# A change to a kernel

A Trainium2 kernel in raw Bass. Each change is traced through the code before it is run; then its result is given, and at the end why.

## The inputs

From the reference program:

~~~python
kernel_name = 'mk_seq_postln_d2_jaxref_r8_927d2f'
~~~

The reference program's inputs, by name, type and shape:

~~~text
L0_attn_x: float32 [4, 512, 256]
L0_attn_wq: float32 [256, 2048]
L0_attn_w_down: float32 [256, 128]
L0_attn_w_up: float32 [128, 4096]
L0_attn_wo: float32 [2048, 256]
L0_ffn_W_router: float32 [256, 8]
L0_ffn_W_gate: float32 [256, 688]
L0_ffn_W_up: float32 [256, 688]
L0_ffn_W_down: float32 [688, 256]
L0_ffn_sA_gate: float32 [256, 8]
L0_ffn_sB_gate: float32 [8, 688]
L0_ffn_sA_up: float32 [256, 8]
L0_ffn_sB_up: float32 [8, 688]
L0_ffn_sA_down: float32 [688, 8]
L0_ffn_sB_down: float32 [8, 256]
L0_ffn_A_gate: float32 [8, 256, 8]
L0_ffn_B_gate: float32 [8, 8, 688]
L0_ffn_A_up: float32 [8, 256, 8]
L0_ffn_B_up: float32 [8, 8, 688]
L0_ffn_A_down: float32 [8, 688, 8]
L0_ffn_B_down: float32 [8, 8, 256]
L0_ffn_expert_bias: float32 [8]
L1_attn_Wq: float32 [256, 2048]
L1_attn_Wk: float32 [256, 2048]
L1_attn_Wv: float32 [256, 2048]
L1_attn_Wo: float32 [2048, 256]
L1_attn_bo: float32 [256]
L1_ffn_gate_w: float32 [64, 256]
L1_ffn_w_gate: float32 [64, 256, 176]
L1_ffn_w_up: float32 [64, 256, 176]
L1_ffn_w_down: float32 [64, 176, 256]
L1_ffn_sw_gate: float32 [256, 352]
L1_ffn_sw_up: float32 [256, 352]
L1_ffn_sw_down: float32 [352, 256]
~~~

## The kernel

This version passes the check below. Parts that the changes do not touch are left out, as marked.

~~~python
from contextlib import ExitStack
import numpy as np
import concourse.bass as bass
from concourse import mybir
ALU = mybir.AluOpType
ACT = mybir.ActivationFunctionType
AX_X = mybir.AxisListType.X
F32 = mybir.dt.float32
F32R = mybir.dt.float32r
BF16 = mybir.dt.bfloat16
U32 = mybir.dt.uint32
P = 128
BATCH, T, D = 4, 512, 256
# ... lines 14 to 21 left out
F0, E0, R0 = 688, 8, 8
NL = (1 + E0) * R0
NA = E0 + 2 * NL
NX, NB = 80, 104
# ... lines 26 to 44 left out
def program(nc, io, out):
    ctx = ExitStack()
    with ctx:
# ... lines 48 to 54 left out
        def place(name, kb, shape, dt=F32):
            with ExitStack() as stack:
                if kb:
                    stack.enter_context(nc.sbuf_tensor(name + "_below", [P, int(kb * 256)], F32))
                return stack.enter_context(nc.sbuf_tensor(name, shape, dt))
# ... lines 60 to 63 left out
        ebias = place("ebias", 17.5, [P, E0])
# ... lines 65 to 71 left out
        wq_in = place("wq_in", 80, [P, KD, 2 * DH])
        wk_in = place("wk_in", 82, [P, 2 * DH])
        wq = [place(f"wq{h}", 83 + 2 * h, [P, KD, 2 * DH], F32R) for h in range(2)]
        wk = [place(f"wk{h}", 87 + h, [P, 2 * DH], F32R) for h in range(2)]
        U = place("U", 89, [P, HEADS, D])
        U_low = place("U_low", 89, [P, HEADS, D], F32R)
        U_high = place("U_high", 174, [P, HEADS, D], F32R)
        qT = place("qT", 105, [P, 2, BATCH, T])
        kT = place("kT", 121, [P, 2, BATCH, T])
        prod = [[place(f"prod{i}{j}", 137 + 8 * i + 4 * j, [P, 2, T]) for j in range(2)] for i in range(2)]
        nm = place("nm", 153.25, [P, 2, TPB])
        rs = place("rs", 153.5, [P, 2, TPB])
        rinv = place("rinv", 153.75, [P, 2, TPB])
        wd_in = place("wd_in", 154, [P, KD, DH])
        wd = [place(f"wd{h}", 155 + h, [P, KD, DH], F32R) for h in range(2)]
        wv = place("wv", 157, [P, HEADS, DH])
        wvT = place("wvT", 191, [P, HEADS, DH])
        wo = place("wo", 174, [P, HEADS, D])
        identr = place("identr", 207, [P, P], F32R)
        probs = [place(f"probs{i}", 154 + 5 * i, [P, 10 * P]) for i in range(2)]
        pT = place("pT", 164, [P, TPB - 1, T], F32R)
        pT_low = place("pT_low", 191, [P, TPB - 1, T], F32R)
        pT_end = place("pT_end", 207, [P, P])
# ... lines 95 to 101 stand in the diff
        dn_high = [place(f"dn_high{j}", at, [M0, FT0 // 2, D + NL], F32R) for j, at in enumerate((198.6875, 150))]
        ldn = place("ldn", 140, [NL, D])
        gu = [place(f"gu{h}", 20 + 11 * h, [P, KD, 2, F0], F32R) for h in range(2)]
        lb_wide = place("lb_wide", 42, [P, 2, F0], F32R)
        lb_rest = place("lb_rest", 47.5, [NB, 2, F0], F32R)
        la = [place(f"la{h}", 53 + 1.25 * h, [P, KD, NA], F32R) for h in range(2)]
        x1T = [[place(f"x1T{i}{h}", at + 4 * h, [P, KD, T], F32R) for h in range(2)] for i, at in enumerate((60, 102))]
        xaT_wide = place("xaT_wide", 68, [P, 2, T], F32R)
        xaT_rest = place("xaT_rest", 56, [NB, 2, T], F32R)
        gated = [place(f"gated{h}", 72 + 2 * h, [M0, T]) for h in range(2)]
        hidT = place("hidT", 76, [M0, FT0, T])
        hid_low = place("hid_low", 76, [M0, FT0, T], F32R)
        hid_high = [place(f"hid_high{j}", at, [M0, 2, T], F32R) for j, at in enumerate((170, 186, 154))]
        haT = place("haT", 88, [NL, T])
        xa = place("xa", 90, [P, TPB, 2 * NX])
        ha = place("ha", 92.5, [P, TPB, NL])
        x1s = place("x1s", 94, [P, TPB, D])
        stat = place("stat", 19.25, [P, TPB, 6])
        meanvar = place("meanvar", 19.375, [P, TPB, 2])
        vareps = place("vareps", 19.5, [P, TPB])
        rstd = place("rstd", 19.625, [P, TPB])
        sig = place("sig", 99, [P, TPB, E0])
        biased = place("biased", 99.25, [P, TPB, E0])
# ... lines 125 to 127 left out
        one0 = place("one0", 100.25, [P, TPB, E0])
        one1 = place("one1", 100.5, [P, TPB, E0])
        picked = place("picked", 100.75, [P, TPB, E0])
        den = place("den", 101, [P, TPB])
        wexp = place("wexp", 101.25, [P, TPB, 1 + E0])
        wnext = place("wnext", 101.5, [P, TPB, 1 + E0])
# ... lines 134 to 144 left out
        wk3_later = [place(f"wk3_later{h}", at, [P, CHUNKS - 1, KD, CH], F32R) for h, at in enumerate((190, 98))]
        x2T = [[place(f"x2T{b}{h}", at + 4 * h, [P, KD, T], F32R) for h in range(2)] for b, at in enumerate((60, 20, 28, 36))]
# ... lines 147 to 161 left out
        x3T = [[place(f"x3T{i}{h}", a, [P, KD, T], F32R) for h, a in enumerate(at)]
               for i, at in enumerate(((100, 117), (109, 113), (32, 36), (48, 52)))]
        rows = [place(f"rows{i}", at, [P, TPB, ROW]) for i, at in enumerate((61, 56, 104, 40))]
# ... lines 165 to 184 left out
        same = place("same", 40, [P, GROUPS, P], F32R)
# ... lines 186 to 188 left out
        onehot = [place(f"onehot{h}", at, [P, TOK], F32R) for h, at in enumerate((32, 76))]
# ... lines 190 to 210 left out
        eg = [place(f"eg{i}", at, [P, 4, 2, 2, I1]) for i, at in enumerate(EXPERTS_AT)]
        ed = [place(f"ed{i}", at + 11, [IH, 4, 2, D]) for i, at in enumerate(EXPERTS_AT)]
# ... lines 213 to 216 left out
        ones = place("ones", 19, [P, 1])
# ... lines 218 to 222 left out
        wd_hi, wd_lo = sem("wd_hi"), sem("wd_lo")
        w0_hi, w0_lo, w0_first = wd_hi, wd_lo, 1
# ... lines 225 to 228 left out
        wv_turned, wvT_ready, u_ready, u_copied = sem("wv_turned"), sem("wvT_ready"), sem("u_ready"), sem("u_copied")
# ... lines 230 to 251 left out
        y_ready, y_scaled, y_summed, y_copied = sem("y_ready"), sem("y_scaled"), sem("y_summed"), sem("y_copied")
        idx_ready, idx_turned, same_ready, sidx_ready = sem("idx_ready"), sem("idx_turned"), sem("same_ready"), sem("sidx_ready")
        wslot_ready, scattered = sem("wslot_ready"), sem("scattered")
        sums_loaded = [wd_loaded, wvo_loaded, wq_loaded, wk_loaded]
        sums_loaded_first = (16, 32, 16 * PAIRS, 16 * PAIRS)
        out_done = sem("out_done")
        shift_ready = sem("shift_ready")
        onehot_ready, onehot_first = gw_turned, 1
        last_done, last_done_first = x3_ready, TILES
        y_rest_ready, y_rest_first = nmx4_ready, BATCH
        wq3_loaded, wk3_loaded, wv3_loaded, wo3_loaded = (
            sem("wq3_loaded"), sem("wk3_loaded"), sem("wv3_loaded"), sem("wo3_loaded"))
        wq3_ready, wk3_ready, wo3_ready = sem("wq3_ready"), sem("wk3_ready"), sem("wo3_ready")
        pool3, wv3_ready, x2_ones = sem("pool3"), sem("wv3_ready"), sem("x2_ones")
        x2_turned, x2Thi_ready, x2Tlo_ready = sem("x2_turned"), sem("x2Thi_ready"), sem("x2Tlo_ready")
        ks_stored = sem("ks_stored")
        q_ready, q_copied, qs_ready = sem("q_ready"), sem("q_copied"), sem("qs_ready")
        k_ready, khi_ready, klo_ready = sem("k_ready"), sem("khi_ready"), sem("klo_ready")
        g_ready, g_copied = sem("g_ready"), sem("g_copied")
        ksb_ready, kv_ready, kvhi_ready, kvlo_ready = (
            sem("ksb_ready"), sem("kv_ready"), sem("kvhi_ready"), sem("kvlo_ready"))
        qk_ready, norm_ready, kvo_ready = sem("qk_ready"), sem("norm_ready"), sem("kvo_ready")
        qt_ready, qnhi_ready, qnlo_ready, kvohi_ready, kvolo_ready = (
            sem("qt_ready"), sem("qnhi_ready"), sem("qnlo_ready"), sem("kvohi_ready"), sem("kvolo_ready"))
# ... lines 276 to 282 stand in the diff
        var_ready, rstd_ready = sem("var_ready"), sem("rstd_ready")
        x1_ready, x1_turned, x1hi_ready, x1lo_ready = sem("x1_ready"), sem("x1_turned"), sem("x1hi_ready"), sem("x1lo_ready")
        logits_ready, sig_ready, xa_ready, xa_turned = sem("logits_ready"), sem("sig_ready"), sem("xa_ready"), sem("xa_turned")
        xahi_ready, xalo_ready = sem("xahi_ready"), sem("xalo_ready")
        gate_ready, gated_ready, hid_ready = sem("gate_ready"), sem("gated_ready"), sem("hid_ready")
        down_ready, ha_ready, ha_turned, haT_ready, ffn_ready = (
            sem("down_ready"), sem("ha_ready"), sem("ha_turned"), sem("haT_ready"), sem("ffn_ready"))
        ffn_added = sem("ffn_added")
        wo3_hi, wo3_hi_first = chi_ready, BATCH
# ... lines 292 to 297 stand in the diff
        x_dram = io["L0_attn_x"].rearrange("b (i p) d -> b p i d", p=P)
        out_dram = out.rearrange("b (i p) d -> b p i d", p=P)
        wq_dram = io["L0_attn_wq"].rearrange("(k p) n -> p k n", p=P)
        wup_dram = io["L0_attn_w_up"].rearrange("p (h w d) -> p h w d", w=2, d=DH)
        wo_dram = io["L0_attn_wo"].rearrange("(h p) n -> p h n", p=DH)
        def gate_banks(b, m):
            return (5, 6) if m != 1 else (4, 7) if b < 2 else (2, 7)
        def x3_bank(b, k):
            return (1, 5)[k] if b < 2 else k
        def gate_buffer(b, m):
            return gated4[1 if b < 2 and m == 1 else 0]
        def shared_bank(b, h):
            return 7 if h else 4 if b < 2 else 2
        SCATTERED = GROUPS - 2
        last_banks = ((5, 6), (0, 1), (3, 4), (2, 7))
        down_dram = io["L1_ffn_w_down"].rearrange("x (p k) n -> p x (k n)", k=2)
        def wait_rows(engine, b):
            engine.wait_ge(rows_stored[b], rows_stored_first[b] + (48 if b == 0 else 32))
        def wait_gathered(engine, quarters):
            for q in quarters:
                engine.wait_ge(gathered[q], 16 * (GROUPS // 4))
        w0_pieces = [([h[:, k, w, :] for h in gu], gu_in[:, k, w, :]) for w in (1, 0) for k in range(KD)]
        w0_pieces.insert(2, ([h[:] for h in la], la_in[:]))
        w0_pieces.append(([lb_wide[0:64], lb_rest[0:64]], lb_in[0:64]))
# ... lines 322 to 325 left out
        def xa_bank(b):
            return 4 if b else 5
        OUT_TILES = (2, 3, 0, 1)
        def out_bank(i):
            return BW if i >= 2 else BO
        block = ctx.enter_context(nc.Block())
        @block.sync
        def _(sp):
            for b in range(BATCH):
                sp.dma_start(acc[:, b * TPB:(b + 1) * TPB, :], x_dram[b]).then_inc(x_in[b], 16)
            def load_pair(g):
                wait_past(sp, wq_lo, g)
                sp.dma_start(wq_in[:], wq_dram[:, :, bass.ds(g * (2 * DH), 2 * DH)]).then_inc(wq_loaded, 16)
                wait_past(sp, wk_lo, g)
                sp.dma_start(wk_in[:].rearrange("p (h d) -> p h d", h=2),
                             wup_dram[:, bass.ds(g * 2, 2), 0, :]).then_inc(wk_loaded, 16)
            load_pair(0)
            sp.dma_start(rope[:], io["rope"].rearrange("w p t -> p w t")).then_inc(rope_loaded, 16)
            sp.dma_start(wv[:], wup_dram[:, :, 1, :]).then_inc(wvo_loaded, 16)
            sp.dma_start(wo[:], wo_dram).then_inc(wvo_loaded, 16)
            with sp.Fori(1, PAIRS) as g:
                load_pair(g)
            sp.wait_ge(out_ready, 2 * STEPS * (PAIRS - 2))
# ... lines 349 to 359 stand in the diff
                    sp.dma_start(la_in[:, :, at:at + R0], io["L0_ffn_sA_" + name].rearrange("(k p) n -> p k n", p=P)).then_inc(la_loaded, 16)
# ... lines 361 to 366 stand in the diff
                             io["L0_ffn_W_down"][inner, :].rearrange("(i p) n -> p i n", p=size)).then_inc(dn_loaded, 16)
                sp.dma_start(dn[0:size, lo:hi, D:D + R0],
                             io["L0_ffn_sA_down"][inner, :].rearrange("(i p) n -> p i n", p=size)).then_inc(dn_loaded, 16)
                for i in range(lo, hi):
                    sp.dma_start(dn[0:size, i, D + R0:D + NL].rearrange("p (e r) -> p e r", r=R0),
                                 io["L0_ffn_A_down"][:, F0S[i][0]:F0S[i][0] + size, :].rearrange("e p r -> p e r")).then_inc(dn_loaded, 16)
            sp.dma_start(ebias[:], io["L0_ffn_expert_bias"].rearrange("(a e) -> a e", a=1).broadcast_to([P, E0])).then_inc(la_loaded, 16)
            w3 = {n: io["L1_attn_W" + n].rearrange("(k p) n -> p k n", p=P) for n in "qkv"}
            wo3_dram = io["L1_attn_Wo"].rearrange("(j p) n -> p j n", p=P)
            sp.wait_ge(roped, 4 * STEPS * PAIRS)
            load_small()
            sp.dma_start(bo_sb[:], io["L1_attn_bo"].rearrange("(a e) -> a e", a=1).broadcast_to([P, D])).then_inc(dn_loaded, 16)
            sp.wait_ge(acc_added, 4 * STEPS * PAIRS)
            sp.dma_start(ldn[0:R0, :], io["L0_ffn_sB_down"]).then_inc(dn_loaded, 16)
            sp.dma_start(ldn[R0:NL, :], io["L0_ffn_B_down"].rearrange("e r n -> (e r) n")).then_inc(dn_loaded, 16)
            def load_chunk(c):
                cols = bass.ds(c * CH, CH)
                wait_past(sp, wq3_ready, PPC * c)
                sp.dma_start(wq3_in[:], w3["q"][:, :, cols]).then_inc(wq3_loaded, 16)
                wait_past(sp, wv3_ready, c)
                sp.dma_start(wv3_in[:], w3["v"][:, :, cols]).then_inc(wv3_loaded, 16)
                sp.dma_start(wv_end[:], io["L1_attn_Wv"][D - 1:D, cols].broadcast_to([P, CH])).then_inc(wv3_loaded, 16)
                wait_past(sp, wo3_ready, PPC * c)
# ... lines 390 to 392 left out
            def load_key_sums(n, half):
# ... lines 394 to 396 left out
                sp.dma_start(ksb[half][:], ks_dram[half:half + 1, :].broadcast_to([P, CH])).then_inc(ksb_ready, 16)
# ... lines 398 to 410 left out
            for w, name in enumerate(("gate", "up")):
                sp.dma_start(sw_in[:, :, w, :], io["L1_ffn_sw_" + name].rearrange("(k p) n -> p k n", p=P)).then_inc(sw_loaded, 16)
            sp.dma_start(gw_in[:], io["L1_ffn_gate_w"]).then_inc(sw_loaded, 16)
            sp.dma_start(swd[:, 0, :], io["L1_ffn_sw_down"][0:118, :]).then_inc(sw_loaded, 16)
            sp.dma_start(swd[0:117, 1:3, :], io["L1_ffn_sw_down"][118:352, :].rearrange("(i p) n -> p i n", p=117)).then_inc(sw_loaded, 16)
            load_key_sums(BLOCKS - 1, (BATCH - 1) % 2)
            def load_hidden(s):
                i = s % RING
                for w, name in enumerate(("gate", "up")):
                    sp.dma_start(eg[i][:, :, w, :, :].rearrange("p x k n -> p x (k n)"),
                                 io["L1_ffn_w_" + name].rearrange("x (p k) n -> p x (k n)", k=2)[:, 4 * s:4 * s + 4, :]).then_inc(e_loaded[i], 16)
# ... lines 422 to 460 left out
        def _(pool):
            nc.gpsimd.memset(ident[:], 0.0).then_inc(zeroed, 1)
            nc.gpsimd.memset(causal[:], 0.0).then_inc(zeroed, 1)
            nc.gpsimd.memset(ones[:], 1.0).then_inc(consts_ready, 1)
# ... lines 465 to 500 left out
                rotate((qT, kT)[idx % 2], idx // 2, idx, idx % 2, None)
            def pair(g, first, last):
                for n in range(STEPS - LOOK if last else STEPS):
                    b = (n + LOOK) // 2 % BATCH
                    if n == 3 and not last:
                        weights_rest(wq[1][:], wq_in[:], wq[0][:], g * STEPS + LOOK + n, wq_hi, g + 2, wq_lo)
                    if n == 4 and not last:
                        weights_rest(wk[1][:], wk_in[:], wk[0][:], g * STEPS + LOOK + n, wk_hi, g + 2, wk_lo)
                    before = g * (4 * STEPS) + 4 * (2 * (n // 2) - 2)
                    if first and n < STEPS - LOOK:
                        before = None
                    rotate((qT, kT)[n % 2], b, g * STEPS + (LOOK + n), n % 2, before)
                    if first and n < HEADS // 2 - 1:
                        u_rest(n + 1, LOOK + n + 1)
                        pool.wait_ge(ulo_ready, ulo_first + n + 2)
            pair(0, True, False)
            with pool.Fori(1, PAIRS - 1) as g:
                pair(g, False, False)
            pair(PAIRS - 1, False, True)
            def x2_rest(b):
                pool.wait_ge(x2hi_ready, b + 1)
                t = slice(b * TPB, b * TPB + TPB)
                nc.gpsimd.memset(x2[0][:, t, D - 1:D].bitcast(F32), 1.0).then_inc(x2_ones, 1)
                nc.gpsimd.memset(x2[1][:, t, D - 1:D].bitcast(F32), 0.0).then_inc(x2_ones, 1)
# ... lines 525 to 530 stand in the diff
                    pool.wait_ge(la_loaded, 8 * 16)
                if m == 1:
# ... lines 533 to 548 stand in the diff
            pool.wait_ge(w0_lo, w0_first + 7)
            root(2)
            root(3)
            x2_rest(0)
            pool.wait_ge(acc_added, 4 * STEPS * PAIRS)
            pool3_done = [0, 0]
            def halve(whole, hi, lo, ready, between=None):
                one = ones[0:whole.shape[0], :]
                if len(whole.shape) == 3:
                    one = one.rearrange("p (a n) -> p a n", a=1)
                nc.gpsimd.tensor_tensor(hi, whole, one.broadcast_to(list(whole.shape)), ALU.mult).then_inc(pool3, 1)
                pool3_done[1] += 1
                if between:
                    between()
                pool.wait_ge(pool3, pool3_done[0] + pool3_done[1])
                nc.gpsimd.tensor_tensor(lo, whole, hi.bitcast(F32), ALU.subtract).then_inc(ready, 1)
            def halve_wq3(p):
                j = slice(p * P, (p + 1) * P)
                halve(wq3_in[:, :, j], wq3[0][:, :, j], wq3[1][:, :, j], wq3_ready)
            def halve_wo3(p):
                halve(wo3_in[:, p, :], wo3[0][:, p, :], wo3[1][:, p, :], wo3_ready)
            def halve_wk3(c, between=None):
                pool.wait_ge(wk3_loaded, 16 * c + 16)
# ... lines 572 to 576 left out
            def centre_wv3(c):
                pool.wait_ge(wv3_loaded, 32 * c + 32)
                nc.gpsimd.tensor_tensor(wv3[:], wv3_in[:], wv_end[:].rearrange("p (a n) -> p a n", a=1).broadcast_to([P, KD, CH]),
# ... lines 580 to 606 left out
            def root16(b, n):
                at = slice(b * TPB, b * TPB + TPB)
                pool.wait_ge(var_ready, n)
                nc.gpsimd.tensor_tensor(rstd16[:, at], vareps16[:, at], halfp[:], ALU.pow).then_inc(rstd_ready, 1)
            def chunk3(c, first, last):
                for b in range(BATCH):
                    n = c * BATCH + b
                    for i in range(TPB):
# ... lines 615 to 620 left out
                        nc.gpsimd.tensor_tensor(qk[:], q3[:], ksb[b % 2][:], ALU.mult).then_inc(qk_ready, 1)
# ... lines 622 to 681 left out
        def _(act):
            def copy(o, i):
                return nc.scalar.activation(o, i, ACT.Copy)
# ... lines 685 to 700 left out
            nc.scalar.dma_start(wd_in[:], io["L0_attn_w_down"].rearrange("(k p) n -> p k n", p=P)).then_inc(wd_loaded, 16)
# ... lines 702 to 718 left out
            for j in range(4):
                act.wait_ge(wv_turned, j + 1)
# ... lines 721 to 780 left out
            def scores0(b):
                act.wait_ge(logits_ready, b + 1)
                if b == 0:
                    act.wait_ge(w0_lo, w0_first + 3)
                bank = logits_bank(b)
                nc.scalar.activation(sig[:].rearrange("p (k i) e -> p k i e", k=2),
                                     ps[:, bank:bank + 2, 0:2 * NA].rearrange("p k (i c) -> p k i c", i=2)[:, :, :, 0:E0],
                                     ACT.Sigmoid).then_inc(sig_ready, 1)
            def xa_halves(b):
                for w in range(2):
                    act.wait_ge(xa_turned, b * 2 + (w + 1))
                    copy(xaT_wide[0:64, w, :], ps[0:64, xa_bank(b) + w, :])
                    copy(xaT_rest[0:NX, w, :], ps[0:NX, xa_bank(b) + w, :]).then_inc(xahi_ready, 1)
# ... lines 794 to 810 left out
            def ffn0(b, last):
                for m, (f, size) in enumerate(F0S):
                    act.wait_ge(gate_ready, b * FT0 + (m + 1))
                    if m >= 2:
                        act.wait_ge(hid_ready, b * FT0 + (m - 1))
                    nc.scalar.activation(gated[m % 2][0:size, :], ps[0:size, m % 2, :], ACT.Silu).then_inc(gated_ready, 1)
                    act.wait_ge(hid_ready, b * FT0 + (m + 1))
                    copy(hid_high[m // 2][0:size, m % 2, :], hidT[0:size, m, :]).then_inc(hidhi_ready, 1)
                    if b == 0 and m in (1, 2):
                        dn_halves(m - 1)
                    if m == 4 and not last:
                        x1_halves(b + 1)
                    if m == 3 and last:
                        x2_halves(0, 4)
                if not last:
                    scores0(b + 1)
                else:
                    x2_halves(1, 4)
                    x2_halves(2, 4)
                act.wait_ge(ha_turned, b + 1)
                copy(haT[:], ps[0:NL, 6, :]).then_inc(haT_ready, 1)
                if not last:
                    xa_halves(b + 1)
# ... lines 834 to 843 stand in the diff
            def relu(o, i):
                return nc.scalar.activation(o, i, ACT.Relu)
            def keys(n, p, bank=1):
                act.wait_ge(k_ready, 4 * n + (p + 1))
                if p == 0 and not (isinstance(n, int) and n == 0):
                    act.wait_ge(g_ready, 2 * n)
                relu(k3[0][:, p, :], ps[:, bank, :]).then_inc(khi_ready, 1)
            def grams(n, half):
                for k in (1, 0):
                    act.wait_ge(g_ready, 2 * n + (2 - k))
                    if k == 1 and not (isinstance(n, int) and n == 0):
                        act.wait_ge(kv_ready, n)
                        act.wait_ge(ksb_ready, 16 * n)
                    copy(g3[:, k, :], ps[:, 2 + k, :]).then_inc(g_copied, 1)
                    if k == 1:
                        act.wait_ge(g_copied, 2 * n + 1)
                        nc.scalar.dma_start(ks_dram[half:half + 1, :], g3[P - 1:P, 1, :]).then_inc(ks_stored, 16)
            def turned(u):
                act.wait_ge(qt_ready, u + 1)
                if not (isinstance(u, int) and u == 0):
                    act.wait_ge(out3_ready, u)
                copy(qn3[0][:], ps[:, 4, :].rearrange("p (j t) -> p j t", j=PPC)).then_inc(qnhi_ready, 1)
            def x3_halves(b):
# ... lines 867 to 979 left out
            def gate(s):
# ... lines 981 to 996 left out
            gate(0)
            for s in range(GROUPS):
# ... lines 999 to 1002 left out
                if s + 1 < GROUPS:
                    gate(s + 1)
# ... lines 1005 to 1021 left out
        def _(dve):
# ... lines 1023 to 1033 left out
            def products(idx, parity, early, between=None):
# ... lines 1035 to 1037 left out
                for w in range(2):
                    if w and between is not None:
                        o_rest(between)
                    nc.vector.tensor_tensor(prod[parity][w][:], ps[:, BA:BA + 2, :],
                                            rope[:, w:w + 1, :].broadcast_to([P, 2, T]), ALU.mult).then_inc(products_ready, 1)
# ... lines 1043 to 1080 left out
            def statistics(tiles, n):
                nc.vector.memset(scratch[:], 0.0)
                for i, a in enumerate(tiles):
# ... lines 1084 to 1097 left out
            def step(g, n, first, last):
# ... lines 1099 to 1120 left out
                if last:
# ... lines 1122 to 1124 left out
                    if n == 5:
                        dve.wait_ge(rstd_ready, 1)
                        nc.vector.scalar_tensor_tensor(out=shift1[:], in0=meanvar[:, :, 0], scalar=-1.0, in1=rstd[:],
                                                       op0=ALU.mult, op1=ALU.mult).then_inc(shift_ready, 1)
# ... lines 1129 to 1134 left out
            def add(s, n):
                b, hh = n // 2, n % 2
                dve.wait_ge(rinv_ready, s + 1)
                for j, i in enumerate(OUT_TILES):
# ... lines 1139 to 1142 left out
                    nc.vector.scalar_tensor_tensor(out=a, in0=ps[:, out_bank(i), (i % 2) * D:(i % 2 + 1) * D],
                                                   scalar=rinv[:, hh, i:i + 1], in1=a,
                                                   op0=ALU.mult, op1=ALU.add).then_inc(acc_added, 1)
# ... lines 1146 to 1154 left out
            def norm1(b, part):
                if part == 0:
                    statistics(tiles(b), None)
                if part == 1:
                    dve.wait_ge(rstd_ready, 2 * b)
                    dve.wait_ge(x1_turned, 2 * b)
                    for i, a in enumerate(tiles(b)):
                        nc.vector.tensor_scalar(x1s[:, i, :], a, meanvar[:, i, 0:1], rstd[:, i:i + 1],
                                                ALU.subtract, ALU.mult).then_inc(x1_ready, 1)
                if part == 2:
                    for i, a in enumerate(tiles(b)):
                        link(nc.vector.tensor_scalar(a, a, meanvar[:, i, 0:1], rstd[:, i:i + 1], ALU.subtract, ALU.mult))
            def route0(b):
                bank = logits_bank(b)
                dve.wait_ge(sig_ready, b + 1)
                link(nc.vector.tensor_tensor(biased[:], sig[:], ebias[:].rearrange("p (a e) -> p a e", a=1).broadcast_to([P, TPB, E0]),
# ... lines 1171 to 1180 left out
                for n, o in enumerate((one0, one1)):
                    link(nc.vector.tensor_tensor(o[:], iota8[:, 0:E0].rearrange("p (a e) -> p a e", a=1).broadcast_to([P, TPB, E0]),
                                                 topf[:, :, n:n + 1].broadcast_to([P, TPB, E0]), ALU.is_equal))
# ... lines 1184 to 1186 left out
                link(nc.vector.tensor_tensor(picked[:], one0[:], sig[:], ALU.mult))
# ... lines 1188 to 1190 left out
                link(nc.vector.tensor_scalar(den[:], den[:], 1e-8, float(R0), ALU.add, ALU.mult))
# ... lines 1192 to 1194 left out
                link(nc.vector.tensor_tensor(wnext[:, :, 1:1 + E0], picked[:],
                                             den[:].rearrange("p (i a) -> p i a", a=1).broadcast_to([P, TPB, E0]), ALU.mult))
                settle()
                for k in range(2):
                    nc.vector.tensor_tensor(
                        xa[:, 2 * k:2 * k + 2, :].rearrange("p i (w c) -> p i w c", w=2)[:, :, :, NL:NX],
                        ps[:, bank + k, 0:2 * NA].rearrange("p (i c) -> p i c", i=2)[:, :, E0:NA].rearrange(
                            "p i (w c) -> p i w c", w=2)[:, :, :, NL - R0:NL],
                        wnext[:, 2 * k:2 * k + 2, E0:E0 + 1].rearrange("p i (a e) -> p i a e", a=1).broadcast_to([P, 2, 2, R0]),
                        ALU.mult)
                for i in range(TPB):
                    w = wnext[:, i:i + 1, :].rearrange("p a (e r) -> p a e r", r=1).broadcast_to([P, 2, 1 + E0, R0])
                    nc.vector.tensor_tensor(
                        xa[:, i, :].rearrange("p (w c) -> p w c", w=2)[:, :, 0:NL].rearrange("p w (e r) -> p w e r", r=R0),
                        ps[:, bank + i // 2, (i % 2) * NA + E0:(i % 2 + 1) * NA].rearrange("p (w e r) -> p w e r", w=2, r=R0),
                        w, ALU.mult).then_inc(xa_ready, 1)
            def take_weights():
                link(nc.vector.tensor_scalar(wexp[:], wnext[:], 1.0, None, ALU.mult))
            def xa_rests(b):
                for w in range(2):
                    dve.wait_ge(xahi_ready, b * 2 + (w + 1))
                    rest(xaT_wide[64:P, w, :], ps[0:64, xa_bank(b) + w, :], xaT_rest[0:64, w, :])
                    rest(xaT_rest[96:NB, w, :], ps[64:NL, xa_bank(b) + w, :], xaT_rest[64:NL, w, :]).then_inc(xalo_ready, 1)
# ... lines 1218 to 1221 left out
            def norm2(b):
                for i, a in enumerate(tiles(b)):
                    nc.vector.tensor_scalar(a, a, meanvar[:, i, 0:1], rstd[:, i:i + 1],
                                            ALU.subtract, ALU.mult).then_inc(x2_ready, 1)
            def add_bias(b):
                dve.wait_ge(x2lo_ready, b + 1)
                r = acc[:, b * TPB:(b + 1) * TPB, :]
                return nc.vector.tensor_tensor(r, r, bo_sb[:].rearrange("p (a n) -> p a n", a=1).broadcast_to([P, TPB, D]), ALU.add)
# ... lines 1230 to 1240 left out
            def ffn0(b, last):
                for m, (f, size) in enumerate(F0S):
# ... lines 1243 to 1245 left out
                    nc.vector.tensor_tensor(hidT[0:size, m, :], gated[m % 2][0:size, :], ps[0:size, 2 + m % 2, :],
                                            ALU.mult).then_inc(hid_ready, 1)
# ... lines 1248 to 1251 left out
                    if m < 3 and not last:
                        norm1(b + 1, m)
                    if m == 4 and not last:
                        x1_rests(b + 1)
                    if m == 3 and last:
                        x2_rests(0, 4)
                    if m == 4 and last:
                        dve.wait_ge(dn_loaded, 13 * 16)
                        link(add_bias(0))
                hid_rest(b, FT0 - 1)
                if not last:
                    route0(b + 1)
                else:
                    x2_rests(1, 4)
                    link(add_bias(1))
                for i in range(TPB):
                    if last and i == 2:
                        x2_rests(2, 4)
                        link(add_bias(2))
                    dve.wait_ge(down_ready, b * TPB + (i + 1))
                    nc.vector.tensor_tensor(ha[:, i, :].rearrange("p (e r) -> p e r", r=R0),
                                            ps[:, i, D:D + NL].rearrange("p (e r) -> p e r", r=R0),
                                            wexp[:, i, :].rearrange("p (e r) -> p e r", r=1).broadcast_to([P, 1 + E0, R0]),
                                            ALU.mult).then_inc(ha_ready, 1)
# ... lines 1276 to 1287 stand in the diff
            link(nc.vector.memset(wnext[:], 1.0 / R0))
            dve.wait_ge(w0_lo, w0_first + 4)
            route0(0)
            take_weights()
            o_rest(STEPS * PAIRS - 1)
            xa_rests(0)
            add(STEPS * PAIRS - 1, STEPS - 1)
            dve.wait_ge(acc_added, 4 * STEPS * PAIRS)
            for b in range(BATCH):
                ffn0(b, b == BATCH - 1)
            def relu_rest(o, whole, hi):
                return nc.vector.scalar_tensor_tensor(out=o, in0=whole, scalar=0.0, in1=hi.bitcast(F32),
                                                      op0=ALU.max, op1=ALU.subtract)
            def keys(n, p, bank=1):
                dve.wait_ge(khi_ready, 4 * n + (p + 1))
                relu_rest(k3[1][:, p, :], ps[:, bank, :], k3[0][:, p, :]).then_inc(klo_ready, 1)
            def turned(u):
                dve.wait_ge(qnhi_ready, u + 1)
                rest(qn3[1][:], ps[:, 4, :].rearrange("p (j t) -> p j t", j=PPC), qn3[0][:]).then_inc(qnlo_ready, 1)
            def add3(u, tile):
                a = acc[:, tile, :]
                dve.wait_ge(out3_ready, u + 1)
                nc.vector.tensor_tensor(a, a, ps[:, 6 + tile % 2, 0:D], ALU.add).then_inc(added3, 1)
            def statistics16(b, source, between=None):
# ... lines 1312 to 1319 left out
                at = slice(b * TPB, b * TPB + TPB)
                nc.vector.tensor_scalar(vareps16[:, at], meanvar16[:, at, 1], EPS, None, ALU.add).then_inc(var_ready, 1)
            def rows4(b):
                dve.wait_ge(rstd_ready, b + 9)
                for i in range(TPB):
                    t = b * TPB + i
                    nc.vector.tensor_scalar(rows[b][:, i, 0:D], acc[:, t, :], meanvar16[:, t, 0:1], rstd16[:, t:t + 1],
                                            ALU.subtract, ALU.mult).then_inc(x3_ready, 1)
# ... lines 1328 to 1335 left out
            def chunk3(c, first, last):
                for b in range(BATCH):
                    n = c * BATCH + b
                    for i in range(TPB):
# ... lines 1340 to 1358 left out
                        if i == 1:
                            for k in range(2):
                                dve.wait_ge(kvohi_ready, 2 * n + (k + 1))
                                at = slice(2 * k, 2 * k + 2)
                                rest(kvo[1][:, at, :], ps[:, 3 + 2 * k, :].rearrange("p (j n) -> p j n", j=2),
                                     kvo[0][:, at, :]).then_inc(kvolo_ready, 1)
# ... lines 1365 to 1377 left out
                        nc.vector.tensor_tensor(qs[:].rearrange("p (h e) -> p h e", e=64), q3[:].rearrange("p (h e) -> p h e", e=64),
                                                nrm[:].rearrange("p (h a) -> p h a", a=1).broadcast_to([P, CH // 64, 64]),
                                                ALU.mult).then_inc(qs_ready, 1)
# ... lines 1381 to 1413 left out
            def hidden4(b, m):
# ... lines 1415 to 1418 left out
                nc.vector.tensor_tensor(hid4[0:size, m, :], gate_buffer(b, m)[0:size, :], ps[0:size, gate_banks(b, m)[1], :],
                                        ALU.mult).then_inc(hid4_ready, 1)
            def bcast(ap, shape):
                return ap.broadcast_to(shape)
# ... lines 1423 to 1432 left out
            def list_tokens(b):
                dve.wait_ge(marked_turned, b + 1)
                dve.wait_ge(consts4, 2)
                link(nc.vector.scalar_tensor_tensor(out=cand[0][:], in0=ps[:, 3, 0:2 * P], scalar=0.0, in1=countdown[:, b, :],
                                                    op0=ALU.is_lt, op1=ALU.mult))
# ... lines 1438 to 1444 left out
            def choose(b):
# ... lines 1446 to 1451 left out
                nc.vector.tensor_tensor(rows[b][:, :, D:ROW], e4[:], bcast(sm4[:].rearrange("p (i a) -> p i a", a=1), [P, TPB, E1]),
                                        ALU.mult).then_inc(scored, 1)
# ... lines 1454 to 1456 left out
            def take_slots():
                dve.wait_ge(slots_turned, 1)
                nc.vector.tensor_scalar(idxf[:], ps[:, 3, 2 * P:2 * P + GROUPS], -1.0, float(TOK), ALU.mult, ALU.add).then_inc(idx_ready, 1)
# ... lines 1460 to 1487 left out
            def match_slots(q):
                dve.wait_ge(idx_turned, q + 1)
                at = slice(4 * q, 4 * q + 4)
                nc.vector.tensor_tensor(same[:, at, :], ps[:, q % 2, :].rearrange("p (s n) -> p s n", s=4),
                                        bcast(idxf[:, at].rearrange("p (s a) -> p s a", a=1), [P, 4, P]), ALU.is_equal).then_inc(same_ready, 1)
# ... lines 1493 to 1495 left out
            def find_repeats(h):
                at = slice(2 * h, 2 * h + 2)
# ... lines 1498 to 1501 left out
                link(nc.vector.tensor_tensor(masked[:], same[:, at, :], bcast(tri[:].rearrange("p (a n) -> p a n", a=1), [P, 2, P]), ALU.mult))
                settle()
                link(nc.vector.tensor_reduce(again[:, at], masked[:], AX_X, ALU.max))
            def scatter_rows():
# ... lines 1506 to 1508 left out
                for o in range(2):
                    link(nc.vector.tensor_scalar(spare[:, o:GROUPS:2], idxf[:, o:GROUPS:2], -1.0, lane[:, o:o + 1], ALU.mult, ALU.add))
                settle()
                link(nc.vector.tensor_tensor(spare[:], spare[:], again[:], ALU.mult))
                settle()
                nc.vector.tensor_tensor(sidx[:], spare[:], idxf[:], ALU.add).then_inc(sidx_ready, 1)
            def weigh(q):
# ... lines 1516 to 1518 left out
                for s in range(4 * q, 4 * q + 4):
                    link(nc.vector.tensor_tensor(wtmp[:, s, :], xg[:, s, D + 4 * s:D + 4 * s + 4], quarter[:], ALU.mult))
                settle()
                nc.vector.tensor_reduce(wslot[:, 4 * q:4 * q + 4], wtmp[:, 4 * q:4 * q + 4, :], AX_X, ALU.add).then_inc(wslot_ready, 1)
            def hidden_rows(s):
                dve.wait_ge(actE_ready, s + 1)
                wait_past(dve, hE_turned, s)
                nc.vector.tensor_tensor(hE[:], actE[:], ps[:, 1, I1:2 * I1], ALU.mult).then_inc(hE_ready, 1)
            def rest_of_outputs(s):
                dve.wait_ge(y_scaled, s + 1)
                nc.vector.scalar_tensor_tensor(out=y_rest[s % 2][:], in0=ps[:, 3, 0:D], scalar=wslot[:, s:s + 1], in1=y_in[s % 2][:],
                                               op0=ALU.mult, op1=ALU.subtract).then_inc(y_rest_ready, 1)
# ... lines 1531 to 1546 left out
            for s in range(GROUPS):
# ... lines 1548 to 1562 left out
                if s in (12, 13):
                    h = s - 12
                    settle()
                    for half, index in enumerate((idxf[:, s + 2:s + 3], spare[:, h:h + 1])):
                        nc.vector.tensor_scalar(onehot[h][:, half * (TOK // 2):(half + 1) * (TOK // 2)], tokens[:], index, None,
                                                ALU.is_equal).then_inc(onehot_ready, 1)
            def add_sums(b):
                dve.wait_ge(sums_loaded[b], sums_loaded_first[b] + 16)
                dve.wait_ge(y_summed, SCATTERED // 2 + b + 1)
                for j, bank in enumerate(last_banks[b]):
# ... lines 1573 to 1576 left out
            def first_sums():
                dve.wait_ge(y_summed, SCATTERED // 2 + 1)
                for j, bank in enumerate(last_banks[0]):
# ... lines 1580 to 1587 left out
            def last_shift(b):
                dve.wait_ge(rstd_ready, 13 + b)
                at = slice(b * TPB, b * TPB + TPB)
                nc.vector.scalar_tensor_tensor(out=shift16[:, at], in0=meanvar16[:, at, 0], scalar=-1.0, in1=rstd16[:, at],
                                               op0=ALU.mult, op1=ALU.mult).then_inc(shift_ready, 1)
            def last_tiles():
                b = BATCH - 1
                dve.wait_ge(rstd_ready, 13 + b)
                for t in range(b * TPB, b * TPB + TPB):
                    nc.vector.tensor_scalar(fin[:, t, :], fin[:, t, :], meanvar16[:, t, 0:1], rstd16[:, t:t + 1],
                                            ALU.subtract, ALU.mult).then_inc(last_done, 1)
# ... lines 1599 to 1606 left out
        def _(pe):
            def mm3(o, lhs, rhs, start, stop):
                for j, (a, c) in enumerate(HALVES):
# ... lines 1610 to 1658 left out
            def turn_wv():
                pe.wait_ge(wvo_loaded, 32)
                for j in range(4):
# ... lines 1662 to 1666 left out
                    last.then_inc(wv_turned, 1)
# ... lines 1668 to 1721 left out
            def step(g, n, first, last_pair):
# ... lines 1723 to 1747 left out
                for i in range(TPB):
# ... lines 1749 to 1757 left out
                    for k in range(i + 1):
                        at = k if i != 1 else k + 1
                        off = P * (i * (i + 1) // 2 + k)
                        last = pe.transpose(ps[:, bank, at * P:(at + 1) * P], probs[hh][:, off:off + P], ident[:])
# ... lines 1762 to 1779 left out
            def turn_xa(b, which=(0, 1)):
                pe.wait_ge(xa_ready, b * TPB + TPB)
                pe.wait_ge(x1lo_ready, b * KD + KD)
                for w in which:
                    for i in range(TPB):
                        last = pe.transpose(ps[0:NX, xa_bank(b) + w, i * P:(i + 1) * P], xa[:, i, w * NX:(w + 1) * NX], ident[:])
# ... lines 1786 to 1798 left out
            def ffn0(b, first, last_one):
                def base(m, w):
                    base_products(b, m, w)
                def lora(m, w):
                    f, size = F0S[m]
                    pe.matmul(ps[0:size, 2 * w + m % 2, :], lb_wide[:, w, f:f + size], xaT_wide[:, w, :], start=False, stop=False)
                    last = pe.matmul(ps[0:size, 2 * w + m % 2, :], lb_rest[:, w, f:f + size], xaT_rest[:, w, :],
# ... lines 1806 to 1837 left out
                for i in range(TPB):
# ... lines 1839 to 1842 left out
                    for m, (f, size) in enumerate(F0S):
                        rows_in = hid_high[m // 2][0:size, m % 2, t]
                        pe.matmul(ps[:, i, 0:D + NL], rows_in, dn_high[m // 3][0:size, m % 3, :], start=m == 0, stop=False)
                        pe.matmul(ps[:, i, 0:D + NL], rows_in, dn_low[0:size, m, :], start=False, stop=False)
                    if i == 0:
                        pe.wait_ge(hidlo_ready, hidlo_first + b * FT0 + FT0)
                    for m, (f, size) in enumerate(F0S):
                        last = pe.matmul(ps[:, i, 0:D + NL], hid_low[0:size, m, t], dn_high[m // 3][0:size, m % 3, :],
                                         start=False, stop=m == FT0 - 1)
                    last.then_inc(down_ready, 1)
                for i in range(TPB):
# ... lines 1854 to 1856 left out
                    last = pe.transpose(ps[0:NL, 6, i * P:(i + 1) * P], ha[:, i, :], ident[:])
# ... lines 1858 to 1864 left out
            pe.wait_ge(w0_lo, w0_first + 3)
            first_products(0)
            pv_and(STEPS * PAIRS - 1, STEPS - 1)
            pe.wait_ge(w0_lo, w0_first + 3)
# ... lines 1869 to 1871 left out
            pe.wait_ge(w0_lo, w0_first + 7)
# ... lines 1873 to 2042 left out
            def down4_products(b, h):
                if h == 0:
                    pe.wait_ge(hid4_ready, b * FT1 + FT1)
                for j in range(2):
                    i = 2 * h + j
                    for m, (f, size) in enumerate(F1T):
# ... lines 2049 to 2075 left out
            def turn_indices(q):
# ... lines 2077 to 2080 left out
                for s in range(4):
                    last = pe.transpose(ps[:, q % 2, s * P:(s + 1) * P],
                                        idxf[:, 4 * q + s:4 * q + s + 1].broadcast_to([P, P]), ident[:])
# ... lines 2084 to 2094 left out
            def gate_up(s):
                pe.wait_ge(xsT_ready, s + 1)
                pe.wait_ge(e_loaded[s % RING], e_loaded_first[s % RING] + 64 * (s // RING) + 64)
# ... lines 2098 to 2168 left out
            def last_rows(b):
# ... lines 2170 to 2176 left out
                for i in range(TPB):
# ... lines 2178 to 2181 left out
                    for h in range(2):
                        for j, part in enumerate((y_in[h], y_rest[h])):
# ... lines 2184 to 2205 left out
def kernel(**inputs):
# ... lines 2207 to 2209 left out
    arrays, io = {}, {}
    for name in _INS + ["rope"]:
        a = rope_tables() if name == "rope" else np.ascontiguousarray(inputs[name])
        arrays[f"in_{name}_dram"] = a
        io[name] = nc.dram_tensor(f"in_{name}_dram", a.shape, mybir.dt.from_np(a.dtype), kind="ExternalInput").ap()
    out = nc.dram_tensor("out_0_dram", (BATCH, T, D), F32, kind="ExternalOutput").ap()
    program(nc, io, out)
    return run_bass_kernel_spmd(nc, [arrays], core_ids=[0]).results[0]["out_0_dram"]
~~~

## The check

Each version is built for the chip and then run in the instruction-level simulator with its race detector on. The run must end, and the outputs must be finite and agree with the reference within bounds. A version can fail by a data race, a semaphore race, a deadlock, NaN or inf, wrong values, a read of memory that it has not written, or a refusal by the build. The simulator fills memory that was never written with NaN and refuses most reads of bytes that still belong to an earlier tile.

## Change 1, to the kernel above

~~~diff
--- before.py
+++ after.py
@@ -95,7 +95,7 @@
         oT_high = place("oT_high", 172, [P, T], F32R)
         oT_low = place("oT_low", 197, [P, T], F32R)
         gu_in = place("gu_in", 89, [P, KD, 2, F0])
-        lb_in = place("lb_in", 137, [NB, 2, F0])
+        lb_in = place("lb_in", 137, [NX, 2, F0])
         dn = place("dn", 174, [M0, FT0, D + NL])
         la_in = place("la_in", 143, [P, KD, NA])
         dn_low = place("dn_low", 191, [M0, FT0, D + NL], F32R)
@@ -276,7 +276,7 @@
         out3_ready, added3 = sem("out3_ready"), sem("added3")
         gu_loaded, lb_loaded, la_loaded, dn_loaded = sem("gu_loaded"), sem("lb_loaded"), sem("la_loaded"), sem("dn_loaded")
         e_loaded = x_in + [gu_loaded, lb_loaded]
-        e_loaded_first = (16, 16, 16, 16, 32, 192)
+        e_loaded_first = (16, 16, 16, 16, 32, 96)
         rows_stored = [sem("rows_stored"), rope_loaded, la_loaded, dn_loaded]
         rows_stored_first = (0, 16, 16 * 8, 16 * 13)
         dchain = sem("dchain")
@@ -292,6 +292,7 @@
         wq3_hi, wq3_hi_first = xhi_ready, KD * BATCH
         hidhi_ready, hidhi_first = pt_copied, 4 * STEPS * PAIRS
         hidlo_ready, hidlo_first = ptlo_ready, 3 * STEPS * PAIRS
+        rows_zeroed, rows_zeroed_first = wv_turned, 4
         x2_ready, x2hi_ready, x2lo_ready = sem("x2_ready"), sem("x2hi_ready"), sem("x2lo_ready")
         LOOK = 4
         PROJECTIONS = STEPS * PAIRS
@@ -349,11 +350,6 @@
             for w, name in enumerate(("gate", "up")):
                 sp.dma_start(gu_in[:, :, w, :], io["L0_ffn_W_" + name].rearrange("(k p) n -> p k n", p=P)).then_inc(gu_loaded, 16)
             def load_small():
-                for w, name in enumerate(("gate", "up")):
-                    sp.dma_start(lb_in[0:R0, w, :], io["L0_ffn_sB_" + name]).then_inc(lb_loaded, 16)
-                    sp.dma_start(lb_in[R0:NL, w, :], io["L0_ffn_B_" + name].rearrange("e r n -> (e r) n")).then_inc(lb_loaded, 16)
-                    for at in range(NL, NB, R0):
-                        sp.dma_start(lb_in[at:at + R0, w, :], io["L0_ffn_B_" + name][E0 - 1]).then_inc(lb_loaded, 16)
                 sp.dma_start(la_in[:, :, 0:E0], io["L0_ffn_W_router"].rearrange("(k p) n -> p k n", p=P)).then_inc(la_loaded, 16)
                 for w, name in enumerate(("gate", "up")):
                     at = E0 + w * NL
@@ -361,6 +357,10 @@
                     for k in range(KD):
                         sp.dma_start(la_in[:, k, at + R0:at + NL].rearrange("p (e r) -> p e r", r=R0),
                                      io["L0_ffn_A_" + name].rearrange("e (k p) r -> k p e r", p=P)[k]).then_inc(la_loaded, 16)
+                for w, name in enumerate(("gate", "up")):
+                    sp.dma_start(lb_in[0:R0, w, :], io["L0_ffn_sB_" + name]).then_inc(lb_loaded, 16)
+                    sp.dma_start(lb_in[R0:NL, w, :], io["L0_ffn_B_" + name].rearrange("e r n -> (e r) n")).then_inc(lb_loaded, 16)
+                    sp.dma_start(lb_in[NL:NX, w, :], io["L0_ffn_B_" + name][E0 - 1]).then_inc(lb_loaded, 16)
             for lo, hi, size in ((0, 4, 115), (4, 6, 114)):
                 inner = slice(F0S[lo][0], F0S[hi - 1][0] + size)
                 sp.dma_start(dn[0:size, lo:hi, 0:D],
@@ -525,6 +525,9 @@
                 nc.gpsimd.tensor_tensor(x2[1][:, t, 0:D - 1], acc[:, t, 0:D - 1], x2[0][:, t, 0:D - 1].bitcast(F32),
                                         ALU.subtract).then_inc(x2lo_ready, 1)
             pool.wait_ge(roped, 4 * PROJECTIONS)
+            nc.gpsimd.memset(lb_rest[64:96].bitcast(F32), 0.0).then_inc(rows_zeroed, 1)
+            nc.gpsimd.memset(xaT_rest[64:96].bitcast(F32), 0.0).then_inc(rows_zeroed, 1)
+            pool.wait_ge(rows_zeroed, rows_zeroed_first + 2)
             pool.wait_ge(gu_loaded, 32)
             for m, (halves, whole) in enumerate(w0_pieces):
                 if m == 2:
@@ -533,16 +536,15 @@
                     root(1)
                     pool.wait_ge(rstd_ready, 1)
                 if m == 5:
-                    pool.wait_ge(lb_loaded, 192)
+                    pool.wait_ge(lb_loaded, 96)
                 one = ones[0:whole.shape[0], :]
                 if len(whole.shape) == 3:
                     one = one.rearrange("p (a n) -> p a n", a=1)
                 nc.gpsimd.tensor_tensor(halves[0], whole, one.broadcast_to(list(whole.shape)), ALU.mult).then_inc(w0_hi, 1)
                 pool.wait_ge(w0_hi, w0_first + m + 1)
                 nc.gpsimd.tensor_tensor(halves[1], whole, halves[0].bitcast(F32), ALU.subtract).then_inc(w0_lo, 1)
-            one = ones[64:NB, :].rearrange("p (a n) -> p a n", a=1).broadcast_to([NB - 64, 2, F0])
-            nc.gpsimd.tensor_tensor(lb_rest[64:NB], lb_in[64:NB], one, ALU.mult).then_inc(w0_hi, 1)
-            nc.gpsimd.memset(xaT_rest[64:96].bitcast(F32), 0.0)
+            one = ones[64:NX, :].rearrange("p (a n) -> p a n", a=1).broadcast_to([NX - 64, 2, F0])
+            nc.gpsimd.tensor_tensor(lb_rest[64:NX], lb_in[64:NX], one, ALU.mult).then_inc(w0_hi, 1)
             pool.wait_ge(w0_hi, w0_first + 7)
             pool.wait_ge(w0_lo, w0_first + 6)
             nc.gpsimd.tensor_tensor(lb_rest[64:NL], lb_in[64:NL], lb_rest[64:NL].bitcast(F32), ALU.subtract).then_inc(w0_lo, 1)
@@ -834,10 +836,12 @@
                 if not last:
                     x2_rows(b)
             scores0(0)
+            act.wait_ge(rows_zeroed, rows_zeroed_first + 2)
+            act.wait_ge(lb_loaded, 96)
+            copy(lb_wide[64:P], lb_in[0:64])
+            copy(lb_rest[96:NB], lb_in[64:NL])
             act.wait_ge(pv_done, STEPS * PAIRS)
             copy(oT_high[:], ps[:, BO, :]).then_inc(ot_copied, 1)
-            act.wait_ge(w0_lo, w0_first + 7)
-            copy(lb_wide[64:P], lb_in[0:64])
             xa_halves(0)
             for b in range(BATCH):
                 ffn0(b, b == BATCH - 1)
@@ -1276,12 +1280,12 @@
                 if not last:
                     dve.wait_ge(ha_ready, b * TPB + TPB)
                     take_weights()
-                    xa_rests(b + 1)
                 for i, a in enumerate(tiles(b)):
                     dve.wait_ge(ffn_ready, b * TPB + (i + 1))
                     nc.vector.tensor_tensor(a, a, ps[:, i:i + 1, 0:D], ALU.add).then_inc(ffn_added, 1)
                 dve.wait_ge(ffn_added, b * TPB + TPB)
                 if not last:
+                    xa_rests(b + 1)
                     statistics(tiles(b), 2 * b + 3)
                     norm2(b)
             dve.wait_ge(la_loaded, 8 * 16)
~~~

### Trace

1. The hunks, in order.
 - `lb_in` shrinks from `NB` = 104 to `NX` = 80 rows, still at 137 KiB.
 - `e_loaded_first` last entry goes from 192 to 96 (`lb_loaded`).
 - `rows_zeroed` becomes an alias of `wv_turned`, base 4.
 - `load_small` loads `la_in` first, then `lb_in` with three DMAs per w.
 - Pool zeroes `lb_rest[64:96]` and `xaT_rest[64:96]` before the weight pieces and waits for both.
 - Pool's wait on `lb_loaded` becomes 96, the tail multiply covers rows 64:80, and the old late memset goes.
 - ACT drops `act.wait_ge(w0_lo, w0_first + 7)`. It copies `lb_wide[64:P]` and a new `lb_rest[96:NB]` before the `pv_done` wait, behind `rows_zeroed` and `lb_loaded`.
 - DVE moves `xa_rests(b + 1)` behind the four `ffn_added` adds.

2. Load counts. For each w the three DMAs fill rows 0:8, 8:72 and 72:80, with `R0` = 8, `NL` = 72 and `NX` = 80. That gives 2 × 3 × 16 = 96. Before, rows 72:104 took four DMAs, so 2 × 6 × 16 = 192. Both waits and the `e_loaded_first` entry say 96. `la_loaded` keeps its count of transfers. These counts close.

3. Are all rows of `lb_rest` written before the matmul with K = 104? Rows 0:64 come from piece 5 as the low half. Rows 64:80 come from the tail multiply, and 64:72 are then rewritten as the low half. Rows 80:96 hold the memset zeros, and rows 96:104 hold ACT's copy of `lb_in[64:NL]`. In `xaT_rest`, ACT writes 0:80, zeros remain in 80:96, and DVE writes 96:104. The products pair low B with high xa (64:72), high B with the repeated columns (72:80), and B with the rest of xa (96:104). Those are the same terms as before, and rows 80:96 now give zero times zero. Values close.

4. Operand legality. The memsets start at partition 64 and span 32 partitions. ACT's copy reads from 64 and writes from 96 over 8 partitions. Every operand is in SBUF and fp32-sized. Nothing here is illegal for Pool or ACT.

5. Do the zeroes race with later writers? `pool.wait_ge(rows_zeroed, rows_zeroed_first + 2)` waits for 6: four increments from `last.then_inc(wv_turned, 1)` and two from Pool. The tail multiply over 64:80 follows that wait. ACT waits for 6 before `xa_halves(0)` writes `xaT_rest[0:NX]`. The early ACT waits `wv_turned, j + 1` want 1 to 4. Pool's increments follow `roped` at its full count, near the end of attention, while ACT's waits stand in its setup. This closes on the printed users of that semaphore; further aliases in left-out lines are not visible.

6. Is the memory free that early? The zeroes now come right after `pool.wait_ge(roped, 4 * PROJECTIONS)`. `lb_rest` spans 47.5 to 52.875 KiB and `xaT_rest` 56 to 60. The first gu piece, from 20 KiB upward, is written behind the same `roped` wait plus a load. Earlier owners of 42 to 60 KiB are in left-out lines, so this cannot be decided further and carries no finding.

7. Does PE see ACT's unsignalled copies? They precede `copy(xaT_rest...).then_inc(xahi_ready, 1)` on ACT, whose queue the Trainium skill's PSUM page calls strict FIFO. DVE's `xalo_ready` increments follow `xahi_ready`. PE's exact lora wait is left out. A write-after-write clash with Pool does not arise, since Pool writes `lb_wide[0:64]` and `lb_rest[0:96]` while ACT writes 64:128 and 96:104.

8. What else did the removed `act.wait_ge(w0_lo, w0_first + 7)` order? Look for who overwrites `lb_in`. It spans 2 × 688 × 4 = 5504 bytes, from 137 to 142.375 KiB. `ldn = place("ldn", 140, [NL, D])` spans 140 to 141 KiB on partitions 0:72. It lies inside the w = 1 half of `lb_in`, which begins at 139.6875 KiB.
 `ldn` is written by DMA after `sp.wait_ge(acc_added, 4 * STEPS * PAIRS)` and nothing else about Pool's reads of `lb_in`.
 Pool reads `lb_in[0:64]` in piece 5 (`w0_lo` first + 6) and `lb_in[64:NL]` in its last subtract (first + 7).

9. The old chain: Pool's last subtract raises `w0_lo` to first + 7; ACT waits for it, then runs `xa_halves(0)`, raising `xahi_ready`. DVE runs `xa_rests(0)`, which waits for `xahi_ready`, and only then `add(STEPS * PAIRS - 1, STEPS - 1)`, which raises `acc_added` to its total. SP then loads `ldn`. So Pool's reads came before the overwrite.

10. The new chain: ACT waits for `rows_zeroed` at 6, raised before piece 0, and for `lb_loaded` at 96, raised by DMA. Neither follows Pool's reads of `lb_in`. `scores0(0)` waits only for `w0_lo` first + 3. DVE's printed wait is `dve.wait_ge(w0_lo, w0_first + 4)`, which covers pieces 0 to 3 and not piece 5 or the tail. ACT's own reads of `lb_in` remain ordered, through `xahi_ready`.

11. Can PE restore the order? It has `pe.wait_ge(w0_lo, w0_first + 7)`, after `pv_and(STEPS * PAIRS - 1, STEPS - 1)`, a first + 3 wait and three left-out lines. If the last output product that `add` needs were issued after that wait, `acc_added` would still follow Pool. If it stands in the left-out lines before the wait, no edge exists. The first + 7 wait is what lora's `lb_rest` operand needs. DVE's order of `o_rest`, `xa_rests(0)`, `add` needs the turned xa and that product from PE before DVE's first `hidT` product. The likelier reading places both ahead of the wait, but those lines are not printed.

12. Could Pool's own order help? Its `pool.wait_ge(acc_added, ...)` comes after `root(2)`, `root(3)` and `x2_rest(0)`, so Pool follows the adds there and does not hold SP's DMA. `root(2)` and `root(3)` follow first + 7, but `norm1` and `norm2` use them only after `add`. No edge there.

13. The moved `xa_rests(b + 1)`. For b = 0 it reads banks 4 and 5, while the adds read banks 0 to 3. `ffn_ready` depends on `haT_ready`, which ACT raises before `xa_halves(b + 1)`. No printed line makes the `ffn_ready` products need `xalo_ready`, so no cycle shows. `statistics` still follows on DVE.

14. Other buffers the removed wait might have covered: `x1s` at 94 to 98 KiB overlays the second k block of `gu_in`, freed by piece 4. DVE writes it in `norm1(1, 1)` at m = 1, after a gate product that PE issues behind first + 7. That one stays ordered.

15. Weighing. Counts, values and zeroed rows hold. The weak place is the `ldn` DMA over `lb_in` while Pool's piece 5 and tail subtract have no printed ordering before it. It depends on three unseen PE lines, whose likelier content leaves the overwrite unordered. The forecast is a data race between Pool's reads of `lb_in` and the `ldn` load, with a pass as the alternative.

Verdict before the run: it fails with a data race (chance of passing: 40 in 100).

### Result

The version passed the check.

## Why change 1 passed

A near version failed with a data race:

~~~text
RaceCondition: Serialization hazard (Pool instruction with Q7 core 0 writing SBUF partitions 64-79 then Pool instruction with Q7 core 4 writing SBUF partitions 64-79): the earlier instruction is Pool instruction #292 and engine Pool is only synchronized with Pool instructions through #290 when the current instruction issues; two Q7 cores both reading, or both writing, the same 16 SBUF partitions at the same time can corrupt data and hang the Pool engine (seen on trn2 hardware). Make the Pool engine wait for the earlier instruction's completion before it issues the current one.
Earlier instruction:
[cut]
~~~

From that version to this one:

~~~diff
--- before.py
+++ after.py
@@ -528,4 +528,5 @@
             nc.gpsimd.memset(lb_rest[64:96].bitcast(F32), 0.0).then_inc(rows_zeroed, 1)
             nc.gpsimd.memset(xaT_rest[64:96].bitcast(F32), 0.0).then_inc(rows_zeroed, 1)
+            pool.wait_ge(rows_zeroed, rows_zeroed_first + 2)
             pool.wait_ge(gu_loaded, 32)
             for m, (halves, whole) in enumerate(w0_pieces):
@@ -544,5 +545,4 @@
                 nc.gpsimd.tensor_tensor(halves[1], whole, halves[0].bitcast(F32), ALU.subtract).then_inc(w0_lo, 1)
             one = ones[64:NX, :].rearrange("p (a n) -> p a n", a=1).broadcast_to([NX - 64, 2, F0])
-            pool.wait_ge(rows_zeroed, rows_zeroed_first + 2)
             nc.gpsimd.tensor_tensor(lb_rest[64:NX], lb_in[64:NX], one, ALU.mult).then_inc(w0_hi, 1)
             pool.wait_ge(w0_hi, w0_first + 7)
~~~

The easiest place to break is Pool's own write order. The two memsets start at partition 64, so Q7 core 0 writes partitions 64-79. The first multiply in `for m, (halves, whole) in enumerate(w0_pieces):` writes `gu` tiles from partition 0 over 128 partitions, so core 4 writes partitions 64-79. The tiles differ, but the partitions are the same.

The message states the rule: two Q7 cores must not both write the same 16 partitions at once, and Pool must wait for the earlier instruction. The Trainium skill's GPSIMD page agrees that consecutive Pool instructions are no barrier between cores.

In the near version the same `rows_zeroed` wait stood only before the tail multiply. Its message has Pool synchronised through #290 while #292 writes with core 0. #292 is likely a memset and the later instruction likely the first piece's multiply. `pool.wait_ge(gu_loaded, 32)` counts DMAs and orders neither memset.

Here `pool.wait_ge(rows_zeroed, rows_zeroed_first + 2)` stands right after the memsets. Its value is 4 + 2 = 6, so both must complete first. The memsets share one start, so core 0 serves 64-79 in both. In the original kernel the late `xaT_rest` memset followed a tail multiply that also started at partition 64.

On a chip. No chip run of this version is shown, and a pass in the simulator leaves that open.

The trace in hindsight. No step asked which Q7 core writes which partitions. Step 5 quoted `pool.wait_ge(rows_zeroed, rows_zeroed_first + 2)` but justified it only by the tail multiply and by ACT. It missed that the next Pool writes start at partition 0. The slices `lb_rest[64:96]` and `gu`, declared with `P` partitions, show the change of start before any run.

The forecast went wrong in steps 11 and 15. Step 11 admitted that the order around `pe.wait_ge(w0_lo, w0_first + 7)` was not settled, yet called one placement likelier, and step 15 turned that into a race on `ldn`. The overlap in step 8 is real: `ldn` at 140 KiB lies within `lb_in`, which ends at 142.375 KiB. The detector reported no race there in this version; the printed lines do not show the ordering chain.

Step 7's reliance on ACT's queue order is borne out by the pass: the original kernel, which also passes, already left `copy(lb_wide[64:P], lb_in[0:64])` unsignalled before `xa_halves(0)`.

To carry over. When a Pool write starting at partition 64 is moved ahead of Pool writes starting at partition 0, map each one's Q7 cores onto partitions and check that Pool waits for the first to complete, even where the tiles differ.
